# A change to a kernel

A Trainium2 kernel in raw Bass. Each change is traced through the code before it is run; then its result is given, and at the end why.

## The inputs

From the reference program:

~~~python
kernel_name = 'mk_hybrid_d1_jaxref_r8_9f1d19'
~~~

The reference program's inputs, by name, type and shape:

~~~text
L0_attn_a_x: float32 [4, 512, 256]
L0_attn_a_Wq: float32 [256, 256]
L0_attn_a_bq: float32 [256]
L0_attn_a_Wk: float32 [256, 256]
L0_attn_a_bk: float32 [256]
L0_attn_a_Wv: float32 [256, 256]
L0_attn_a_bv: float32 [256]
L0_attn_a_Wo: float32 [256, 256]
L0_attn_a_bo: float32 [256]
L0_attn_b_Wv: float32 [256, 256]
L0_attn_b_Wg: float32 [256, 256]
L0_attn_b_bg: float32 [256]
L0_attn_b_Wq: float32 [256, 256]
L0_attn_b_bq: float32 [256]
L0_attn_b_Wo: float32 [256, 256]
L0_ffn_W1: float32 [1024, 256]
L0_ffn_W2: float32 [256, 1024]
L0_ffn_W3: float32 [1024, 256]
~~~

## The kernel

This version passes the check below. Parts that the changes do not touch are left out, as marked.

~~~python
from contextlib import ExitStack
import concourse.bass as bass
from concourse import mybir
F32 = mybir.dt.float32
F32R = mybir.dt.float32r
ALU = mybir.AluOpType
ACT = mybir.ActivationFunctionType
AX = mybir.AxisListType
P = 128
BATCH, SEQ, D = 4, 512, 256
HEADS, HD = 16, 16
HID = 1024
TT = SEQ // P
KD = D // P
GROUPS = 4
GH = HEADS // GROUPS
PAIRS = HEADS // 2
FT = HID // P
STEPS = PAIRS * TT
LEAD = 13
LAST_GROUP = BATCH * GROUPS
TAIL = 2 * (STEPS * BATCH - LEAD)
TAIL_BANKS = (2, 4, 5, 3, 0, 1)
LN_AT = (30, 0)
QK_AT = ((2, 4), (6, 8), (10, 12), (14, 16))
OUT_AT = ((18,), (22, 24))
V_AT = ((20,), (26, 28))
MAX_AT = 5
NORM_AT = (24, 19, 19)
STAT_AT = (18, 12, 12)
PLACE_AT = 29
SPLIT_AT = STEPS - LEAD
HALF = 64
KROWS, MROW = 3 * HD, 3 * HD
ROW_OF = ((0, 0, 1), (0, 1, 0))
LAG = 2
DMA = 16
EPS = 1e-5
DECAY = 0.95
HAD_AT = (16, 17, 26, 28)
FLY_AT = (3, 5, 7, 9, 11)
FILL = 384
MSCALE = float((1.0 - DECAY) ** 0.5)
QI, KI = 0, 1
QDMAS = 6 * DMA
def build(nc, x, wq, wk, wv, wo, bqk_d, bv, bo, mv_, mg, mq, bgq_d, mo, w1, w2, w3, ident_d, had_d, out):
    ctx = ExitStack()
    with ctx:
        def sb(name, shape, dt=F32):
            return ctx.enter_context(nc.sbuf_tensor(name, shape, dt))
        def sem(name):
            return ctx.enter_context(nc.semaphore(name))
        X = sb("X", [P, BATCH * TT, D])
        XNs = sb("XNs", [P, TT, D])
# ... lines 55 to 58 left out
        PR = sb("PR", [P, 8, SEQ])
# ... lines 60 to 64 left out
        OT = sb("OT", [P, SEQ // 32, 32])
# ... lines 66 to 89 left out
        bst = sb("bst", [P, BATCH * TT, 6])
        mom = sb("mom", [P, BATCH * TT, 2])
        veps = sb("veps", [P, BATCH * TT])
        rstd = sb("rstd", [P, BATCH * TT])
        eps = sb("eps", [P, BATCH * TT])
        mhalf = sb("mhalf", [P, BATCH * TT])
        decay = sb("decay", [P, 1])
        spare = sb("spare", [P, 1])
        nmean = sb("nmean", [P, TT])
        PS = ctx.enter_context(nc.psum_tensor("PS", [P, 8, SEQ], F32))
        KQ0, QK0 = 0, 3
        STACK_BANK, REST_BANK, QK_BANK, V_BANK = (2, 6, 7, 0), 1, {2: 6, 3: 2}, (1, 7)
        OB, MB = PS[:, 6, :], PS[:, 7, :]
        def kq_bank(j):
            return KQ0 + j % 3 if j < TAIL else TAIL_BANKS[(j - TAIL) % 6]
        wscr = nc.dram_tensor("weight_scratch", [3, P, KD * HID], F32, kind="Internal").ap()
        W_UP, W_LIN, W_MEM = range(3)
        def parts(slot):
            v = ring[:, :, :, :, :].rearrange("p u q a n -> p (u q a n)")
            n = KD * HID
            return v[:, 2 * slot * n:(2 * slot + 1) * n], v[:, (2 * slot + 1) * n:(2 * slot + 2) * n]
        def quarter(slot, i):
            return tuple(v[:, i * SEQ:(i + 1) * SEQ] for v in parts(slot))
        x_in = [sem(f"x_in{b}") for b in range(BATCH)]
        first_in = [sem(f"first_in{t}") for t in range(TT)]
        first_xns, wq_in, wk_in, centred = (sem(n) for n in ("first_xns", "wq_in", "wk_in", "centred"))
        sbias_set, sbias_in, sbm_done, mask_done, pad_done, first_f = (
            sem(n) for n in ("sbias_set", "sbias_in", "sbm_done", "mask_done", "pad_done", "first_f"))
        swhi_done, swlo_done, rwhi_done, rwlo_done, stk_ready, stk_tmp, stk_done = (
            sem(n) for n in ("swhi_done", "swlo_done", "rwhi_done", "rwlo_done", "stk_ready", "stk_tmp", "stk_done"))
        nmean_done = sem("nmean_done")
        wv_in, wo_in, bias_in, ident_in, const_in, ones_in = (
            sem(n) for n in ("wv_in", "wo_in", "bias_in", "ident_in", "const_in", "ones_in"))
        w2_in = [sem(f"w2_in{h}") for h in range(2)]
        one_done, zero_done, vone_done, pool_init, whi_done, wlo_done, wol_done = (
            sem(n) for n in ("one_done", "zero_done", "vone_done", "pool_init", "whi_done", "wlo_done", "wol_done"))
        had_ready, fly_done, w2h_done, w2l_done = (
            sem(n) for n in ("had_ready", "fly_done", "w2h_done", "w2l_done"))
        bst_done, mom_done, veps_done, rstd_done, xns_ready, lnT_ready, x_f, x_hi, x_lo = (
            sem(n) for n in ("bst_done", "mom_done", "veps_done", "rstd_done", "xns_ready", "lnT_ready", "x_f", "x_hi",
# ... lines 130 to 135 left out
        st_ready, exp_done, av_done, ot_done, rec_done, otn_done, aof_ready, aoh_done, aol_done, wo_ready, x_done = (
            sem(n) for n in ("st_ready", "exp_done", "av_done", "ot_done", "rec_done", "otn_done", "aof_ready",
                             "aoh_done", "aol_done", "wo_ready", "x_done"))
# ... lines 139 to 142 left out
        g_ready, u_ready, sg_done, hf_done, hh_done, hl_done, y_ready = (
            sem(n) for n in ("g_ready", "u_ready", "sg_done", "hf_done", "hh_done", "hl_done", "y_ready"))
# ... lines 145 to 148 left out
        def rows(qk, n_part, blk):
            return [slice(HALF * blk + i, HALF * blk + KROWS, 3) for i, p in enumerate(ROW_OF[qk]) if p == n_part]
        def by_half(v, raw):
            if raw:
                return v.rearrange("p (c k b) -> p c b k", b=2, k=HALF)
            return v.rearrange("p k (c n) -> p (k c) n", n=P).rearrange("p c (b k) -> p c b k", b=2)
        def split_tile(b, n, part):
            t, more = ((qh, AOh), (ql, AOl))[part]
            return more[:, n % 2, :] if b == 0 and n > 1 else t[:, n % 2, :]
        def ring_rows(b, n, part):
            mt, qk = n // 2, n % 2
            return [(ring[r, b % 2, qk, 4 * mt:4 * mt + 4, :].bitcast(F32),
                     split_tile(b, n, part)[HALF * blk:HALF * blk + HALF, :].bitcast(F32))
                    for r in zip(*(rows(qk, part, blk) for blk in range(2))) for blk, r in enumerate(r)]
        def fly_raw(h):
            return (qf, vst)[h][:, :, :].rearrange("p a n -> p (a n)")
        def fly_half(h):
            return (xf, XNs)[h][:, :, :].rearrange("p a n -> p (a n)")
        def hadamard_part(j):
            return qf[:, j, :]
        def stack_weights(part, w):
            return (W2h, W2l)[part][:, 2 * w:2 * w + 2, :]
        def stack_columns(part, w, k):
            v = stack_weights(part, w)[:, k, :].rearrange("p (g n) -> p g n", n=HALF)[:, :, 0:KROWS]
            return v.rearrange("p g (c i) -> p g c i", i=3)
        def raw_columns(w, k):
            return qf[:, w, :].rearrange("p (k m c h b) -> p k m c h b", k=KD, m=2, h=4, b=2)[:, k, 0, :, :, :]
        def raw_stack(w, k):
            v = raw_columns(w, k)[:, :, 0:2, :].rearrange("p c h b -> p (h b) c")
            return v.unsqueeze(3).broadcast_to([P, 4, HD, 3])
        def rest_weights(part):
            return (W2h, W2l)[part][:, 4, :].rearrange("p (k n) -> p k n", k=KD)
        def rest_columns(part, w, k):
            return rest_weights(part)[:, k, HALF * w:HALF * w + HALF].rearrange("p (b c h) -> p b c h", b=2, h=2)
        def raw_rest(w, k):
            return raw_columns(w, k)[:, :, 2:4, :].rearrange("p c h b -> p b c h")
        def stack_tmp(i):
            return (qh[:, 1, :], ql[:, 1, :], AOl[:, 3, :], AOl[:, 2, :])[i]
        def rest_rows(qk, part):
            return [(ring[r, 0, qk, 2:4, :].bitcast(F32),
                     (qh, ql)[part][HALF * qk + 32 * blk:HALF * qk + 32 * blk + 32, 0, :].bitcast(F32))
                    for r in zip(*(rows(qk, part, blk) for blk in range(2))) for blk, r in enumerate(r)]
        def max_copy(S, blk):
            b, g = S // GROUPS, S % GROUPS
            r = HALF * blk + MROW
            return ring[r:r + 2, b % 2, QI, 2 * g:2 * g + 2, :].bitcast(F32), mT[16 * blk:16 * blk + 16, :]
        block = ctx.enter_context(nc.Block())
        @block.sync
        def _(sp):
# ... lines 198 to 224 left out
            def ring_load(b, n):
                for part in range(2):
                    sp.wait_ge((qk_hi, qk_lo)[part], 4 * b + n + 1)
                    for args in ring_rows(b, n, part):
                        sp.dma_start(*args).then_inc(ring_in[n], DMA)
            def max_rows(S):
                sp.wait_ge(mt_ready, S + 1)
                for blk in range(2):
                    sp.dma_start(*max_copy(S, blk)).then_inc(mrow_in, DMA)
            def weights_in(w):
                sp.wait_ge(scr_w[w], (4 if w == W_MEM else 1) * DMA)
                sp.dma_start(parts(w)[1].bitcast(F32), wscr[w, :, :]).then_inc(w_in[w], DMA)
            def layout(w, j, k, src):
                sp.dma_start(wscr[w, :, j * SEQ:(j + k) * SEQ].rearrange("p (k n) -> p k n", k=KD),
                             src.rearrange("(k p) n -> p k n", p=P)).then_inc(scr_w[w], DMA)
# ... lines 240 to 254 left out
            for b in range(BATCH):
                for s in range(STEPS):
# ... lines 257 to 266 left out
                    if s % 8 == MAX_AT:
                        S = (STEPS * b + s + LEAD) // 8 - 1
# ... lines 269 to 296 left out
        def _(pe):
            def mm(dst, lhsT, rhs, start, stop):
                return nc.tensor.matmul(dst, lhsT, rhs, start=start, stop=stop, skip_group_check=True)
            def split_mm(dst, pairs, start=True, stop=True):
                n = 3 * len(pairs)
                ops = [(l, r) for ll, lh, rl, rh in pairs for l, r in ((ll, rh), (lh, rl), (lh, rh))]
                for i, (l, r) in enumerate(ops):
                    last = mm(dst, l, r, start and i == 0, stop and i == n - 1)
                return last
            def ln_transpose(dt, bank):
                for t in range(TT):
                    last = nc.tensor.transpose(bank[:, t * P:(t + 1) * P], XNs[:, t, dt * P:(dt + 1) * P], ident[:, :])
                last.then_inc(lnT_ready, 1)
            def xt(par, kt):
                return xTl[:, par, kt, :], xTh[:, par, kt, :]
# ... lines 312 to 324 left out
            def project_rows(weights, bank, left):
                ops = [(0, 0, 0), (0, 0, 1)] if left else [(1, 1, 0), (0, 1, 0), (1, 1, 1), (0, 1, 1)]
                for i, (lo, r, kt) in enumerate(ops):
                    last = mm(PS[:, bank, :], weights(lo, kt), xt(0, kt)[r], i == 0 and not left, i == 1 and left)
                return last
            def project_stack(i, left):
                p, w = i // 2, i % 2
                last = project_rows(lambda lo, kt: stack_weights(lo, w)[:, kt, p * P:(p + 1) * P], STACK_BANK[i], left)
                if left:
                    last.then_inc(stk_ready, 1)
            def project_rest(left):
                last = project_rows(lambda lo, kt: rest_weights(lo)[:, kt, :], REST_BANK, left)
                if left:
                    last.then_inc(qk_ready, 2)
            def project_v(b, half, part, bank=MB):
                ops = [(t, kt, l, w) for t in range(2) for kt in range(KD) for l, w in ((0, WAh), (1, WAl), (1, WAh))]
                for i in range(6 * part, 6 * part + 6):
                    t, kt, l, w = ops[i]
                    tok = (2 * half + t) * P
                    last = mm(bank[:, t * D:(t + 1) * D], xt(0, kt)[l][:, tok:tok + P], w[:, 2, kt, :],
                              i % 6 == 0, i % 6 == 5)
                if part == 1:
                    last.then_inc(v_ready, 1)
            def out_projection(half, part, bank=MB):
                for t in range(2):
                    ts = slice((2 * half + t) * P, (2 * half + t + 1) * P)
                    last = split_mm(bank[:, t * D:(t + 1) * D],
                                    [(AOl[:, 2 + part, ts], AOh[:, 2 + part, ts], WOl[:, part, :], WOh[:, part, :])],
                                    part == 0 and t == 0, part == 1)
                if part == 1:
                    last.then_inc(wo_ready, 1)
            def score_qk(U, h):
                b, p, t = U // STEPS, U % STEPS // TT, U % TT
                i, blk = 2 * U + h, 1 - h
                r = HALF * blk
                mm(PS[:, QK0 + i % 3, :], ring[r:r + KROWS, b % 2, QI, p, t * P:(t + 1) * P],
                   ring[r:r + KROWS, b % 2, KI, p, :], True, True).then_inc(s1_ready, 1)
            def score_kq(K, h):
                b, S, i = K // STEPS, K // 8, K % 8
                kt, p = i // 2, 2 * (S % GROUPS) + i % 2
                j, r = 2 * K + h, HALF * h
                mm(PS[:, kq_bank(j), :], ring[r:r + MROW + 2, b % 2, KI, p, kt * P:(kt + 1) * P],
                   ring[r:r + MROW + 2, b % 2, QI, p, :], True, True).then_inc(st_ready, 1)
            def wait_qk(U, h):
                if U in (0, 4) and h == 0:
                    pe.wait_ge(stk_done, U // 2 + 2)
                elif (U % 16 == 0 or U == 8) and h == 0:
                    b, mt = U // STEPS, U % STEPS // 16
                    pe.wait_ge(ring_in[2 * mt], QDMAS * (b + 1))
                    pe.wait_ge(ring_in[2 * mt + 1], QDMAS * (b + 1))
                if 2 * U + h >= 3:
                    pe.wait_ge(max_done, 2 * U + h - 2)
# ... lines 377 to 400 left out
            def keep_busy(count, bank, n):
                for _ in range(count):
                    mm(bank[:, 0:n], AOf[:, 0:P], AOf[:, 0:n], True, True)
# ... lines 404 to 457 left out
            def shared_bank(K, b, s):
# ... lines 459 to 466 left out
                if s % 8 == MAX_AT:
                    S = turned // 8 - 1
# ... lines 469 to 526 left out
                if s in V_AT[1] and more:
                    if s == V_AT[1][0] and b:
                        pe.wait_ge(x_done, 2 * b)
                    elif s == V_AT[1][0]:
                        pe.wait_ge(mt_ready, turned // 8)
# ... lines 532 to 544 left out
            def ffn_begin():
                w1h, w1l = (v.rearrange("p (k n) -> p k n", k=KD) for v in parts(W_UP))
                pe.wait_ge(llo_done, 4)
                pe.wait_ge(x_hi, 2 * (BATCH + 1))
                pe.wait_ge(exp_done, 2 * STEPS * BATCH - 3)
                for k in range(KD):
                    mm(PS[:, 0, :], w1l[:, k, 0:P], xTh[:, 0, k, :], k == 0, False)
                    mm(PS[:, 0, :], w1h[:, k, 0:P], xTh[:, 0, k, :], False, False)
            ffn_begin()
            weigh_values(STEPS * BATCH // 2 - 1)
            def attention_out():
                pe.wait_ge(aol_done, 2 * BATCH)
                for half in range(2):
                    for part in range(2):
                        out_projection(half, part, PS[:, 6 + half, :])
            def ffn_chunk(n, f0, par, last, left=None, left_at=0):
                w1h, w1l = (v.rearrange("p (k n) -> p k n", k=KD) for v in parts(W_UP))
                w3h, w3l = (v.rearrange("p (k n) -> p k n", k=KD) for v in parts(W_LIN))
                def down(f):
                    if f == 0:
                        pe.wait_ge(x_done, 2 * (n + BATCH) - 2 * (n == 0))
                    pe.wait_ge(hl_done, FT * f0 + f + 1)
                    for t in range(TT):
                        ts = slice(t * P, (t + 1) * P)
                        dst, first = (PS[:, 4 + t, 0:D], True) if last else \
                            (PS[:, 4 + t // 2, t % 2 * D:(t % 2 + 1) * D], t % 2 == 0)
                        last_ = split_mm(dst, [(AOl[:, f % 4, ts], AOh[:, f % 4, ts], W2l[:, f, :], W2h[:, f, :])],
                                         f == 0 and first, f == FT - 1)
                        if f == FT - 1 and (last or t % 2):
                            last_.then_inc(y_ready, 1)
                pe.wait_ge(x_hi, 2 * (n + BATCH + 1))
                for f in range(FT):
                    fs = slice(f * P, (f + 1) * P)
                    if FT * f0 + f >= 2:
                        pe.wait_ge(hf_done, FT * f0 + f - 1)
                    banks = ((f % 2, w1l, w1h, g_ready), (2 + f % 2, w3l, w3h, u_ready))
                    if f == 0:
                        for bank, wl, wh, ready in banks[n == 0:]:
                            for k in range(KD):
                                mm(PS[:, bank, :], wl[:, k, fs], xTh[:, par, k, :], k == 0, False)
                                mm(PS[:, bank, :], wh[:, k, fs], xTh[:, par, k, :], False, False)
                        for k in range(KD):
                            pe.wait_ge(x_lo, 2 * (n + BATCH) + k + 1)
                            for bank, wl, wh, ready in banks:
                                last_ = mm(PS[:, bank, :], wh[:, k, fs], xTl[:, par, k, :], False, k == KD - 1)
                                if k == KD - 1:
                                    last_.then_inc(ready, 1)
                    for bank, wl, wh, ready in banks[:2 if f else 0]:
                        split_mm(PS[:, bank, :], [(wl[:, k, fs], wh[:, k, fs]) + xt(par, k) for k in range(KD)])\
                            .then_inc(ready, 1)
                    if left and f == left_at:
                        left()
                    if f >= LAG:
                        down(f - LAG)
                    if f == 4 and not last:
                        pe.wait_ge(xns_ready, n + BATCH + 1)
                        if n == 0:
                            pe.wait_ge(x_done, 2 * BATCH)
                        ln_transpose(0, PS[:, 6, :])
                        ln_transpose(1, PS[:, 7, :])
                for f in range(FT - LAG, FT):
                    down(f)
            def memory_phase():
                wh, wl = (v.rearrange("p (w k n) -> p w k n", w=4, k=KD) for v in parts(W_MEM))
                tiles = ((1, bg_ready), (0, bv_ready), (2, bq_ready))
                def products(par, m, w, x_lo_part, x_hi_part, ready=None):
                    ms_ = slice(m * P, (m + 1) * P)
                    ops = [(wt[:, w, k, ms_], xTh[:, par, k, :]) for k in range(KD) for wt in (wl, wh)] * x_hi_part
                    ops += [(wh[:, w, k, ms_], xTl[:, par, k, :]) for k in range(KD)] * x_lo_part
                    for i, (l, r) in enumerate(ops):
                        last = mm(PS[:, 3 * m + w, :], l, r, i == 0 and x_hi_part, i == len(ops) - 1 and x_lo_part)
                    if ready:
                        last.then_inc(ready, 1)
                def load_out(c, m):
                    pe.wait_ge(ll_done, KD * c + m + 1)
                    for t in range(TT):
                        ts = slice(t * P, (t + 1) * P)
                        last = split_mm(PS[:, 6 + t // 2, t % 2 * D:(t % 2 + 1) * D],
                                        [(AOl[:, m, ts], AOh[:, m, ts], wl[:, 3, m, :], wh[:, 3, m, :])],
                                        m == 0 and t % 2 == 0, m == KD - 1)
                        if m == KD - 1 and t % 2:
                            last.then_inc(y_ready, 1)
                pe.wait_ge(x_lo, 2 * (2 * BATCH + 1))
                for w, ready in tiles:
                    products(0, 0, w, True, True, ready)
                pe.wait_ge(x_done, 4 * BATCH)
                for c in range(BATCH):
                    n = BATCH + c
                    for w, ready in tiles:
                        if w == 2:
                            pe.wait_ge(xns_ready, n + BATCH + 1)
                            for dt in range(KD):
                                ln_transpose(dt, PS[:, 6 + dt, :])
                        products(c % 2, 1, w, True, True, ready)
                    pe.wait_ge(x_f, 2 * (n + BATCH + 1))
                    load_out(c, 0)
                    if c < BATCH - 1:
                        pe.wait_ge(x_hi, 2 * (n + BATCH + 2))
                        for w, _ in tiles:
                            products(1 - c % 2, 0, w, False, True)
                        load_out(c, 1)
# ... lines 646 to 660 left out
        def _(act):
            def hi(dst, src, scale=1.0):
                return nc.scalar.activation(dst, src, ACT.Copy, scale=scale)
            def ln_evacuate(L, dt, bank):
                act.wait_ge(lnT_ready, 2 * L + dt + 1)
                act.wait_ge(x_lo, 2 * L - 1 + dt)
                hi(xf[:, dt, :], bank).then_inc(x_f, 1)
            def ln_hi(L, dt, par):
                act.wait_ge(x_f, 2 * (L - 1) + dt + 1)
                hi(xTh[:, par, dt, :], xf[:, dt, :]).then_inc(x_hi, 1)
            def qk_evacuate(b, n):
                act.wait_ge(qk_ready, 4 * b + n + 1)
                act.wait_ge(qk_lo, 4 * b + n - 1)
                nc.scalar.activation(qf[:, n % 2, :], MB, ACT.Identity, bias=bqk[:, n:n + 1]).then_inc(qk_f, 1)
            def qk_split(b, n):
                act.wait_ge(qk_f, 4 * (b - 1) + n + 1)
                act.wait_ge(ring_in[(n + 2) % 4], QDMAS * (b + (n > 1)))
                hi(qh[:, n % 2, :], qf[:, n % 2, :]).then_inc(qk_hi, 1)
            def v_evacuate(b, half, bank=MB):
                act.wait_ge(v_ready, 2 * b + half + 1)
                if b:
                    act.wait_ge(vp_ready, 4 * b)
                hi(vst[:, 2 * half:2 * half + 2, :].rearrange("p t n -> p (t n)"), bank).then_inc(v_copied, 1)
            def max_evacuate(S, bank=MB):
                act.wait_ge(mps_ready, S + 1)
                if S:
                    act.wait_ge(mrow_in, 2 * DMA * S)
                hi(mT[:, :], bank[0:32, 0:P]).then_inc(mt_ready, 1)
# ... lines 689 to 698 left out
            def weights_hi(w):
                act.wait_ge((wq_in, wk_in, wv_in)[w], DMA)
                if w < 2:
                    last = hi(by_half(WAh[:, w, :, :], False), by_half(qf[:, w, :], True))
                else:
                    last = hi(WAh[:, 2, :, :].rearrange("p k n -> p (k n)"), xf[:, 0, :])
                last.then_inc(whi_done, 1)
            def stack_hi(i):
                w, p = i % 2, i // 2
                act.wait_ge(stk_ready, i + 1)
                nc.scalar.activation(stack_tmp(i), PS[:, STACK_BANK[i], :], ACT.Identity, bias=sbm[:, p, w:w + 1],
                                     scale=smask[:, w:w + 1]).then_inc(stk_tmp, 1)
            def first_split(n):
                act.wait_ge(qk_ready, n + 1)
                nc.scalar.activation(qf[:, n % 2, :], PS[:, QK_BANK[n], :], ACT.Identity, bias=bqk[:, n:n + 1])\
                    .then_inc(first_f, 1)
                act.wait_ge(first_f, n - 1)
                hi(split_tile(0, n, 0), qf[:, n % 2, :]).then_inc(qk_hi, 1)
# ... lines 717 to 721 left out
            for dt in range(KD):
                act.wait_ge(lnT_ready, dt + 1)
                hi(xTh[:, 0, dt, :], PS[:, dt, :]).then_inc(x_hi, 1)
            weights_hi(0)
# ... lines 726 to 730 left out
            act.wait_ge(qk_ready, 2)
            nc.scalar.activation(qh[:, 0, :], PS[:, REST_BANK, :], ACT.Identity, bias=rbias[:, :]).then_inc(qk_hi, 2)
            act.wait_ge(qk_hi, 2)
            for i in (1, 0):
# ... lines 735 to 738 left out
            stack_hi(3)
            act.wait_ge(nmean_done, 1)
            act.wait_ge(rstd_done, 2)
            act.wait_ge(lnT_ready, 2)
            for t in range(TT):
                nc.scalar.activation(XNs[:, t, :], X[:, TT + t, :], ACT.Identity, bias=nmean[:, t:t + 1])\
# ... lines 745 to 747 left out
            for t in range(TT):
                c = slice(TT + t, TT + t + 1)
                act.wait_ge(centred, t + 1)
                last = nc.scalar.activation(XNs[:, t, :], XNs[:, t, :], ACT.Copy, scale=rstd[:, c])
            last.then_inc(xns_ready, 1)
            first_split(3)
            v_evacuate(0, 0, PS[:, V_BANK[0], :])
# ... lines 755 to 802 left out
                    if b:
                        act.wait_ge(wo_ready, 2 * b)
                    hi(AOh[:, 2, :], AOf[:, :]).then_inc(aoh_done, 1)
                if b < BATCH - 1:
                    for n in range(4):
                        if s == QK_AT[n][-1] + 1:
                            qk_split(b + 1, n)
            act.wait_ge(aof_ready, 2 * BATCH)
            hi(AOh[:, 3, :], AOf[:, :]).then_inc(aoh_done, 1)
            def ffn_chunk(n, f0, par, last):
                for f in range(FT):
                    act.wait_ge(g_ready, FT * f0 + f + 1)
                    nc.scalar.activation(PR[:, f % 2, :], PS[:, f % 2, :], ACT.Silu).then_inc(sg_done, 1)
                    act.wait_ge(hf_done, FT * f0 + f + 1)
                    if n == 0 and f == 2:
                        act.wait_ge(wo_ready, 2 * BATCH)
                    hi(AOh[:, f % 4, :], PR[:, 2 + f % 2, :]).then_inc(hh_done, 1)
                    if f == 5 and not last:
                        for dt in range(KD):
                            ln_evacuate(n + BATCH + 1, dt, PS[:, 6 + dt, :])
                            ln_hi(n + BATCH + 1, dt, 1 - par)
            def mem_chunk(n, par):
                c0 = n - BATCH
                def sigmoid(dst, bank, bias, ready, m, done):
                    act.wait_ge(ready, KD * c0 + m + 1)
                    nc.scalar.activation(dst, bank, ACT.Sigmoid, bias=bias).then_inc(done, 1)
                def gate(m):
                    sigmoid(PR[:, m, :], PS[:, 3 * m + 1, :], bgq[:, m:m + 1], bg_ready, m, bsg_done)
                def query(m):
                    sigmoid(PR[:, 2 + m, :], PS[:, 3 * m + 2, :], bgq[:, 2 + m:3 + m], bq_ready, m, bsq_done)
                def load_hi(m):
                    act.wait_ge(load_done, KD * c0 + m + 1)
                    hi(AOh[:, m, :], PR[:, 4 + m, :]).then_inc(lh_done, 1)
                gate(0)
                query(0)
                gate(1)
                load_hi(0)
                for dt in range(KD):
                    ln_evacuate(n + BATCH + 1, dt, PS[:, 6 + dt, :])
                for dt in range(KD):
                    ln_hi(n + BATCH + 1, dt, 1 - par)
                query(1)
                load_hi(1)
            act.wait_ge(const_in, 3 * DMA)
            for c in range(BATCH):
                ffn_chunk(c, c, c % 2, False)
            for c in range(BATCH):
                mem_chunk(BATCH + c, c % 2)
            for c in range(BATCH):
                ffn_chunk(2 * BATCH + c, BATCH + c, c % 2, c == BATCH - 1)
        @block.vector
        def _(dve):
            def pause():
                nc.vector.memset(spare[:, :], 0.0)
            def tile_statistics(x_tile, column):
                return nc.vector.bn_stats(bst[:, column, :], X[:, x_tile, :])
            def moments(n0, count, n):
                dve.wait_ge(bst_done, n)
                pause()
                for t in range(count):
                    last = nc.vector.bn_aggr(mom[:, n0 + t, :], bst[:, n0 + t, :])
                last.then_inc(mom_done, 1)
            def statistics(X0, n0, count, n):
                for t in range(count):
                    last = tile_statistics(X0 + t, n0 + t)
                last.then_inc(bst_done, 1)
                moments(n0, count, n)
            def normalise_tile(x_tile, column, t):
                return nc.vector.tensor_scalar(XNs[:, t, :], X[:, x_tile, :], mom[:, column:column + 1, 0],
                                               rstd[:, column:column + 1], ALU.subtract, ALU.mult)
            def normalise(X0, n0, L):
                if L:
                    dve.wait_ge(lnT_ready, 2 * L)
                for t in range(TT):
                    last = normalise_tile(X0 + t, n0 + t, t)
                last.then_inc(xns_ready, 1)
            def lo(dst, src, h):
                return nc.vector.tensor_tensor(dst, src, h.bitcast(F32), ALU.subtract)
            def row_max(U, h):
                S, p, t = U // 8, U // TT % 2, U % TT
                i, blk = 2 * U + h, 1 - h
                dve.wait_ge(s1_ready, i + 1)
                if U % 8 == 0 and h == 0 and S >= 2:
                    dve.wait_ge(ml_done, S - 1)
                nc.vector.tensor_reduce(mxr[:, S % 2, blk, TT * p + t:TT * p + t + 1], PS[:, QK0 + i % 3, :], AX.X,
                                        ALU.max, negate=True).then_inc(max_done, 1)
# ... lines 889 to 896 left out
            moments(0, TT, 1)
            dve.wait_ge(rstd_done, 1)
            for t in range(TT):
                normalise_tile(t, t, t).then_inc(first_xns, 1)
# ... lines 901 to 915 left out
            nc.vector.tensor_tensor(sbm[:, :, :], sbias[:, :, :], smask[:, :].unsqueeze(1).broadcast_to([P, 2, 2]),
                                    ALU.mult).then_inc(sbm_done, 1)
            def stack_rows(i):
                w, p = i % 2, i // 2
                dve.wait_ge(stk_tmp, i + 1)
                nc.vector.scalar_tensor_tensor(ring[:, 0, w, p, :], PS[:, STACK_BANK[i], :], sbias[:, p, w:w + 1],
                                               stack_tmp(i).bitcast(F32), ALU.add, ALU.subtract).then_inc(stk_done, 1)
# ... lines 923 to 941 left out
            def transpose_out(S):
                dve.wait_ge(av_done, 4 * S + 4)
                if S:
                    dve.wait_ge(otn_done, S)
                else:
                    dve.wait_ge(wol_done, 1)
                nc.vector.transpose(OT[:, :, :].rearrange("p a c -> p (a c)"), OB).then_inc(ot_done, 1)
            def reciprocal_sum(S):
                dve.wait_ge(ot_done, S + 1)
                nc.vector.reciprocal(rec[:, :], OT[:, :, HD]).then_inc(rec_done, 1)
            def transpose_back(S):
                dve.wait_ge(otn_done, S + 1)
                if S > 1:
                    dve.wait_ge(aol_done, S // 2)
                nc.vector.transpose(AOf[:, :], OTn[:, :, :].rearrange("p a c -> p (a c)")).then_inc(aof_ready, 1)
            def add_attention(b, half, bank=MB):
                dve.wait_ge(wo_ready, 2 * b + half + 1)
                dve.wait_ge(bo_added, b + 1)
                v = X[:, TT * b + 2 * half:TT * b + 2 * half + 2, :].rearrange("p t n -> p (t n)")
                nc.vector.tensor_tensor(v, v, bank, ALU.add).then_inc(x_done, 1)
            def w_split_hi(w, i):
                if i == 0:
                    dve.wait_ge(w_in[w], DMA)
                h, raw = quarter(w, i)
                nc.vector.tensor_copy(h, raw.bitcast(F32)).then_inc(lhi_done, 1)
                if w == W_LIN:
                    dve.wait_ge(lhi_done, 4 * w + i + 1)
                    lo(raw, raw.bitcast(F32), h).then_inc(lin_done, 1)
            for K in range(STEPS * BATCH):
# ... lines 971 to 978 left out
                S = K // 8 - 1
# ... lines 980 to 988 left out
                if b < BATCH - 1 and STAT_AT[b] <= s < STAT_AT[b] + 4:
# ... lines 990 to 992 left out
                    elif t == 0:
                        dve.wait_ge(x_done, 2)
                    done = tile_statistics(TT * c + t, TT * c + t)
                    if t == 3:
# ... lines 997 to 999 left out
                if b == BATCH - 1 and s in [k + 1 for k in HAD_AT[2:]]:
                    j = HAD_AT.index(s - 1)
                    h, l = (v[:, 2 * j:2 * j + 2, :].rearrange("p f n -> p (f n)") for v in (W2h, W2l))
                    dve.wait_ge(had_ready, j + 1)
                    nc.vector.tensor_scalar(h, MB, 1.0 / HID ** 0.5, None, ALU.mult).then_inc(w2h_done, 1)
                    dve.wait_ge(w2h_done, j + 1)
                    dve.wait_ge(w2l_done, j)
                    nc.vector.scalar_tensor_tensor(l, MB, 1.0 / HID ** 0.5, h.bitcast(F32), ALU.mult, ALU.subtract)\
                        .then_inc(w2l_done, 1)
                if b == BATCH - 1 and SPLIT_AT <= s < SPLIT_AT + 8:
                    w_split_hi((s - SPLIT_AT) // 4, (s - SPLIT_AT) % 4)
            S = LAST_GROUP - 1
            transpose_out(S)
            reciprocal_sum(S)
            transpose_back(S)
            def prepare(n, X0):
                statistics(X0, 0, TT, n + 6)
            def ffn_chunk(n, f0, c4, X0, last, split_mem=False, prepared=False):
                for f in range(FT):
                    dve.wait_ge(u_ready, FT * f0 + f + 1)
                    dve.wait_ge(sg_done, FT * f0 + f + 1)
                    nc.vector.tensor_tensor(PR[:, 2 + f % 2, :], PR[:, f % 2, :], PS[:, 2 + f % 2, :], ALU.mult)\
                        .then_inc(hf_done, 1)
                    dve.wait_ge(hh_done, FT * f0 + f + 1)
                    lo(AOl[:, f % 4, :], PR[:, 2 + f % 2, :], AOh[:, f % 4, :]).then_inc(hl_done, 1)
                    if f == 1 and n == 0:
                        for half in range(2):
                            add_attention(BATCH - 1, half, PS[:, 6 + half, :])
                    if f == 1 and not last and not prepared:
                        dve.wait_ge(x_done, 2 * (n + BATCH) - 2 * (n == 0))
                        pause()
                        prepare(n, X0)
                    if f == 3 and not last:
                        dve.wait_ge(rstd_done, n + 6)
                        normalise(X0, 0, n + BATCH + 1)
                    if split_mem and f == 5:
                        dve.wait_ge(w_in[W_MEM], DMA)
                        h, raw = quarter(W_MEM, n)
                        nc.vector.tensor_copy(h, raw.bitcast(F32)).then_inc(mem_hi, 1)
                    if split_mem and f == 6:
                        dve.wait_ge(mem_hi, n + 1)
                        lo(raw, raw.bitcast(F32), h).then_inc(mem_lo, 1)
                if last:
                    for t in range(TT):
                        dve.wait_ge(y_ready, 2 * n + t + 1)
                        nc.vector.tensor_tensor(X[:, c4 + t, :], X[:, c4 + t, :],
                                                PS[:, 4 + t, 0:D], ALU.add).then_inc(x_done, 1)
                else:
                    add_output(n, c4, 4)
            def add_output(n, c4, bank):
                for half in range(2):
                    dve.wait_ge(y_ready, 2 * n + half + 1)
                    v = X[:, c4 + 2 * half:c4 + 2 * half + 2, :].rearrange("p t n -> p (t n)")
                    nc.vector.tensor_tensor(v, v, PS[:, bank + half, :], ALU.add).then_inc(x_done, 1)
            def mem_chunk(n, c4, X0, X1):
                c0 = n - BATCH
                for m in range(KD):
                    dve.wait_ge(bsg_done, KD * c0 + m + 1)
                    dve.wait_ge(bv_ready, KD * c0 + m + 1)
                    store, mem = PR[:, 4 + m, :], PR[:, 6 + m, :]
                    nc.vector.scalar_tensor_tensor(store, PS[:, 3 * m, :], MSCALE, PR[:, m, :], ALU.mult, ALU.mult)\
                        .then_inc(bst2_done, 1)
                    dve.wait_ge(bst2_done, KD * c0 + m + 1)
                    nc.vector.tensor_tensor_scan(mem, decay[:, 0:1].broadcast_to([P, SEQ]), store, 0.0, ALU.mult, ALU.add)\
                        .then_inc(scan_done, 1)
                    if m == 0:
                        dve.wait_ge(rstd_done, n + 6)
                        normalise(X0, 0, n + BATCH + 1)
                    dve.wait_ge(scan_done, KD * c0 + m + 1)
                    dve.wait_ge(bsq_done, KD * c0 + m + 1)
                    nc.vector.scalar_tensor_tensor(store, mem, MSCALE, PR[:, 2 + m, :], ALU.mult, ALU.mult)\
                        .then_inc(load_done, 1)
                    dve.wait_ge(lh_done, KD * c0 + m + 1)
                    lo(AOl[:, m, :], store, AOh[:, m, :]).then_inc(ll_done, 1)
                    if m:
                        dve.wait_ge(x_done, 2 * (n + BATCH))
                        pause()
                        prepare(n + 1, X1)
                add_output(n, c4, 6)
            for c in range(BATCH):
                ffn_chunk(c, c, TT * c, TT * ((c + 1) % BATCH), False, True)
            dve.wait_ge(x_done, 4 * BATCH)
            prepare(BATCH, TT)
            for c in range(BATCH):
                mem_chunk(BATCH + c, TT * c, TT * ((c + 1) % BATCH), TT * ((c + 2) % BATCH))
            for c in range(BATCH):
                ffn_chunk(2 * BATCH + c, BATCH + c, TT * c, TT * ((c + 1) % BATCH), c == BATCH - 1, False, c == 0)
        @block.gpsimd
        def _(pool):
            def reciprocal_deviation(n0, count, n):
                pool.wait_ge(mom_done, n)
                nc.gpsimd.tensor_tensor(veps[:, n0:n0 + count], mom[:, n0:n0 + count, 1], eps[:, n0:n0 + count], ALU.add)\
                    .then_inc(veps_done, 1)
                pool.wait_ge(veps_done, n)
                nc.gpsimd.tensor_tensor(rstd[:, n0:n0 + count], veps[:, n0:n0 + count], mhalf[:, n0:n0 + count], ALU.pow)\
                    .then_inc(rstd_done, 1)
            def lo(dst, src, h):
                return nc.gpsimd.tensor_tensor(dst, src, h.bitcast(F32), ALU.subtract)
            def normalise_tile(x_tile, column, t):
                return nc.gpsimd.tensor_scalar(XNs[:, t, :], X[:, x_tile, :], mom[:, column:column + 1, 0],
                                               rstd[:, column:column + 1], ALU.subtract, ALU.mult)
            def x_lo_part(L, dt, par):
                pool.wait_ge(x_hi, 2 * L + dt + 1)
                lo(xTl[:, par, dt, :], xf[:, dt, :], xTh[:, par, dt, :]).then_inc(x_lo, 1)
            def qk_lo_part(b, n):
                pool.wait_ge(qk_hi, 4 * b + n + 1)
                lo(ql[:, n % 2, :], qf[:, n % 2, :], qh[:, n % 2, :]).then_inc(qk_lo, 1)
            def split_max(S):
                pool.wait_ge(max_done, 16 * (S + 1))
                if S:
                    pool.wait_ge(mps_ready, S)
                m = mxr[:, S % 2, :, :]
                nc.gpsimd.tensor_copy(ms[:, :, 0, :].bitcast(F32R), m).then_inc(mh_done, 1)
                pool.wait_ge(mh_done, S + 1)
                nc.gpsimd.tensor_tensor(ms[:, :, 1, :].bitcast(F32R), m, ms[:, :, 0, :], ALU.subtract).then_inc(ml_done, 1)
            def place_values(b, g):
                pool.wait_ge(v_copied, 2 * b + 2)
                if b:
                    pool.wait_ge(av_done, 16 * b + 4 * g - 12)
                cs = slice(g * GH * HD, (g + 1) * GH * HD)
                nc.gpsimd.tensor_tensor(Vp[:, :, GH * g:GH * (g + 1), 0:HD],
                                        vst[:, :, cs].rearrange("p t (h c) -> p t h c", c=HD),
                                        bvt[:, cs].rearrange("p (h c) -> p h c", c=HD).unsqueeze(1)
                                        .broadcast_to([P, TT, GH, HD]), ALU.add).then_inc(vp_ready, 1)
            def divide(S):
                pool.wait_ge(rec_done, S + 1)
                if S > 1 and S % 2 == 0:
                    pool.wait_ge(aof_ready, S // 2)
                c = HD * (S % 2)
                nc.gpsimd.tensor_tensor(OTn[:, :, c:c + HD], OT[:, :, 0:HD],
                                        rec[:, :].unsqueeze(2).broadcast_to([P, SEQ // 32, HD]), ALU.mult)\
                    .then_inc(otn_done, 1)
            def output_lo(n):
                pool.wait_ge(aoh_done, n)
                lo(AOl[:, 2 + (n - 1) % 2, :], AOf[:, :], AOh[:, 2 + (n - 1) % 2, :]).then_inc(aol_done, 1)
            def fly(first, second, total, difference):
                nc.gpsimd.tensor_tensor(total, first, second, ALU.add)
                nc.gpsimd.tensor_tensor(difference, first, second, ALU.subtract).then_inc(fly_done, 1)
            def add_bo(b):
                pool.wait_ge(*((xns_ready, b) if b else (first_xns, TT)))
                v = X[:, TT * b:TT * (b + 1), :]
                nc.gpsimd.tensor_tensor(v, v, bot[:, :].unsqueeze(1).broadcast_to([P, TT, D]), ALU.add).then_inc(bo_added, 1)
            nc.gpsimd.memset(mhalf[:, :], -0.5)
            nc.gpsimd.memset(eps[:, :], EPS).then_inc(pool_init, 1)
            nc.gpsimd.memset(Vp[:, :, :, HD:HD + 1], 1.0).then_inc(pool_init, 1)
            for part in range(2):
                v = (W2h, W2l)[part][:, 0:4, :].bitcast(F32).rearrange("p f n -> p (f n)")\
                    .rearrange("p (g n) -> p g n", n=HALF)[:, :, KROWS:]
                last = nc.gpsimd.memset(v, 0.0)
            last.then_inc(pad_done, 1)
            nc.gpsimd.memset(Vp[:, :, :, HD + 1:], 0.0).then_inc(vone_done, 1)
            pool.wait_ge(pool_init, 2)
            reciprocal_deviation(0, TT, 1)
# ... lines 1153 to 1170 left out
            reciprocal_deviation(TT, TT, 2)
            pool.wait_ge(mom_done, 2)
            nc.gpsimd.tensor_scalar(nmean[:, :], mom[:, TT:2 * TT, 0], -1.0, None, ALU.mult).then_inc(nmean_done, 1)
            def first_lo(n):
                pool.wait_ge(qk_hi, n + 1)
                lo(split_tile(0, n, 1), qf[:, n % 2, :], split_tile(0, n, 0)).then_inc(qk_lo, 1)
# ... lines 1177 to 1186 left out
            for K in range(STEPS * BATCH):
# ... lines 1188 to 1212 left out
                if b == BATCH - 1 and s in FLY_AT:
# ... lines 1214 to 1218 left out
                    elif i == 2:
                        pool.wait_ge(lnT_ready, 2 * (BATCH + 1))
                        pool.wait_ge(w2_in[1], DMA)
                    else:
# ... lines 1223 to 1238 left out
                if b < BATCH - 1 and NORM_AT[b] <= s < NORM_AT[b] + TT:
                    t, c = s - NORM_AT[b], (b + 2) % BATCH
                    if t == 0:
                        pool.wait_ge(rstd_done, (3, 4, 5)[b])
                        pool.wait_ge(lnT_ready, 2 * (b + 2))
                    done = normalise_tile(TT * c + t, TT * c + t, t)
                    if t == TT - 1:
                        done.then_inc(xns_ready, 1)
                if s == 12:
                    add_bo(b)
                if b == BATCH - 1 and SPLIT_AT <= s < SPLIT_AT + 4:
                    n = s - SPLIT_AT
                    pool.wait_ge(lhi_done, n + 1)
                    h, raw = quarter(W_UP, n)
                    lo(raw, raw.bitcast(F32), h).then_inc(llo_done, 1)
            divide(LAST_GROUP - 1)
            output_lo(2 * BATCH)
            def prepare(n, par):
                reciprocal_deviation(0, TT, n + 6)
                for dt in range(KD):
                    x_lo_part(n + BATCH + 1, dt, 1 - par)
            for n in range(3 * BATCH - 1):
                prepare(n, n % 2)
def kernel(**inputs):
    import numpy as np
    import concourse.bacc as bacc
    from concourse import mybir as mb
    from concourse.bass_utils import run_bass_kernel_spmd as run
    a = {k.split("_", 1)[1]: np.asarray(v) for k, v in inputs.items()}
    order = np.arange(D).reshape(2, HEADS // 2, HD).transpose(0, 2, 1).reshape(-1)
    wo = np.zeros((GROUPS, GH, 32, D), np.float32)
    wo[:, :, :HD, :] = a["attn_a_Wo"].T.reshape(GROUPS, GH, HD, D)
    bqk = np.stack([a["attn_a_bq"][order].reshape(KD, P), a["attn_a_bk"][order].reshape(KD, P)], 1).reshape(2 * KD, P).T
    bgq = np.concatenate([a["attn_b_bg"].reshape(KD, P), a["attn_b_bq"].reshape(KD, P)]).T
    had = np.ones((1, 1), np.float32)
    while had.shape[0] < P:
        had = np.block([[had, had], [had, -had]])
    arrays = {
        "x": a["attn_a_x"], "wq": a["attn_a_Wq"].T[:, order], "wk": a["attn_a_Wk"].T[:, order],
        "wv": a["attn_a_Wv"].T, "wo": wo.reshape(GROUPS, P, D), "bqk_d": bqk, "bgq_d": bgq, "bv": a["attn_a_bv"], "bo": a["attn_a_bo"],
        "mv_": a["attn_b_Wv"], "mg": a["attn_b_Wg"], "mq": a["attn_b_Wq"], "mo": a["attn_b_Wo"], "w1": a["ffn_W1"].T, "w2": a["ffn_W2"].T,
        "w3": a["ffn_W3"].T, "ident_d": np.eye(P, dtype=np.float32), "had_d": had.astype(np.float32),
    }
    arrays = {k: np.ascontiguousarray(v) for k, v in arrays.items()}
    nc = bacc.Bacc("TRN2", target_bir_lowering=False, num_devices=1)
    args = {k: nc.dram_tensor(f"in_{k}", v.shape, mb.dt.from_np(v.dtype), kind="ExternalInput").ap()
            for k, v in arrays.items()}
    args["out"] = nc.dram_tensor("out_0", [BATCH, SEQ, D], F32, kind="ExternalOutput").ap()
    build(nc, **args)
    got = run(nc, [{f"in_{k}": v for k, v in arrays.items()}], core_ids=[0])
    return got.results[0]["out_0"]
~~~

## The check

Each version is built for the chip and then run in the instruction-level simulator with its race detector on. The run must end, and the outputs must be finite and agree with the reference within bounds. A version can fail by a data race, a semaphore race, a deadlock, NaN or inf, wrong values, a read of memory that it has not written, or a refusal by the build. The simulator fills memory that was never written with NaN and refuses most reads of bytes that still belong to an earlier tile. The race detector takes semaphore waits and drains, with what follows from them, as order. Queue order serves between TensorE's matmuls and transposes, except in the row-tile case below; on another engine it does not order a compute instruction's write after an earlier compute instruction's read, whatever the distance. It also counts as data races, when nothing orders them, two engines on one PSUM bank and 32-partition quadrant, reads included; two matmuls from different row tiles of one tiling mode into one bank and quadrant; and two Pool instructions in which different Q7 cores both read or both write the same 16 partitions, the cores being counted from each operand's start partition. A wait on an engine's compute instruction covers its earlier compute instructions. Most reads of SBUF or PSUM bytes last written under another tensor's name are refused, padding included.

## Change 1, to the kernel above

~~~diff
--- before.py
+++ after.py
@@ -96,6 +96,7 @@
         decay = sb("decay", [P, 1])
         spare = sb("spare", [P, 1])
         nmean = sb("nmean", [P, TT])
+        nmem = sb("nmem", [P, BATCH * TT])
         PS = ctx.enter_context(nc.psum_tensor("PS", [P, 8, SEQ], F32))
         KQ0, QK0 = 0, 3
         STACK_BANK, REST_BANK, QK_BANK, V_BANK = (2, 6, 7, 0), 1, {2: 6, 3: 2}, (1, 7)
@@ -117,7 +118,7 @@
             sem(n) for n in ("sbias_set", "sbias_in", "sbm_done", "mask_done", "pad_done", "first_f"))
         swhi_done, swlo_done, rwhi_done, rwlo_done, stk_ready, stk_tmp, stk_done = (
             sem(n) for n in ("swhi_done", "swlo_done", "rwhi_done", "rwlo_done", "stk_ready", "stk_tmp", "stk_done"))
-        nmean_done = sem("nmean_done")
+        nmean_done, nmem_done, mem_centred = (sem(n) for n in ("nmean_done", "nmem_done", "mem_centred"))
         wv_in, wo_in, bias_in, ident_in, const_in, ones_in = (
             sem(n) for n in ("wv_in", "wo_in", "bias_in", "ident_in", "const_in", "ones_in"))
         w2_in = [sem(f"w2_in{h}") for h in range(2)]
@@ -809,6 +810,20 @@
                             qk_split(b + 1, n)
             act.wait_ge(aof_ready, 2 * BATCH)
             hi(AOh[:, 3, :], AOf[:, :]).then_inc(aoh_done, 1)
+            def centre(L, c, n):
+                act.wait_ge(lnT_ready, 2 * L)
+                act.wait_ge(nmem_done, n + 1)
+                for t in range(TT):
+                    i = TT * c + t
+                    nc.scalar.activation(XNs[:, t, :], X[:, i, :], ACT.Identity, bias=nmem[:, i:i + 1])\
+                        .then_inc(mem_centred, 1)
+            def scale(c, n):
+                act.wait_ge(rstd_done, n + 10)
+                act.wait_ge(mem_centred, TT * (n + 1))
+                for t in range(TT):
+                    i = TT * c + t
+                    last_ = nc.scalar.activation(XNs[:, t, :], XNs[:, t, :], ACT.Copy, scale=rstd[:, i:i + 1])
+                last_.then_inc(xns_ready, 1)
             def ffn_chunk(n, f0, par, last):
                 for f in range(FT):
                     act.wait_ge(g_ready, FT * f0 + f + 1)
@@ -817,10 +832,14 @@
                     if n == 0 and f == 2:
                         act.wait_ge(wo_ready, 2 * BATCH)
                     hi(AOh[:, f % 4, :], PR[:, 2 + f % 2, :]).then_inc(hh_done, 1)
+                    if n == BATCH - 1 and f == 6:
+                        scale(1, 0)
                     if f == 5 and not last:
                         for dt in range(KD):
                             ln_evacuate(n + BATCH + 1, dt, PS[:, 6 + dt, :])
                             ln_hi(n + BATCH + 1, dt, 1 - par)
+                        if n == BATCH - 1:
+                            centre(2 * BATCH + 1, 1, 0)
             def mem_chunk(n, par):
                 c0 = n - BATCH
                 def sigmoid(dst, bank, bias, ready, m, done):
@@ -843,6 +862,10 @@
                     ln_hi(n + BATCH + 1, dt, 1 - par)
                 query(1)
                 load_hi(1)
+                if c0 < BATCH - 1:
+                    c = (c0 + 2) % BATCH
+                    centre(n + BATCH + 2, c, c0 + 1)
+                    scale(c, c0 + 1)
             act.wait_ge(const_in, 3 * DMA)
             for c in range(BATCH):
                 ffn_chunk(c, c, c % 2, False)
@@ -1012,8 +1035,8 @@
             transpose_out(S)
             reciprocal_sum(S)
             transpose_back(S)
-            def prepare(n, X0):
-                statistics(X0, 0, TT, n + 6)
+            def prepare(n, X0, columns=0):
+                statistics(X0, columns, TT, n + 6)
             def ffn_chunk(n, f0, c4, X0, last, split_mem=False, prepared=False):
                 for f in range(FT):
                     dve.wait_ge(u_ready, FT * f0 + f + 1)
@@ -1029,9 +1052,12 @@
                         dve.wait_ge(x_done, 2 * (n + BATCH) - 2 * (n == 0))
                         pause()
                         prepare(n, X0)
+                    if n == BATCH - 1 and f in (4, 5):
+                        pause()
+                        prepare(f, (f - 3) * TT, (f - 3) * TT)
                     if f == 3 and not last:
                         dve.wait_ge(rstd_done, n + 6)
-                        normalise(X0, 0, n + BATCH + 1)
+                        normalise(X0, X0 if prepared else 0, n + BATCH + 1)
                     if split_mem and f == 5:
                         dve.wait_ge(w_in[W_MEM], DMA)
                         h, raw = quarter(W_MEM, n)
@@ -1051,7 +1077,7 @@
                     dve.wait_ge(y_ready, 2 * n + half + 1)
                     v = X[:, c4 + 2 * half:c4 + 2 * half + 2, :].rearrange("p t n -> p (t n)")
                     nc.vector.tensor_tensor(v, v, PS[:, bank + half, :], ALU.add).then_inc(x_done, 1)
-            def mem_chunk(n, c4, X0, X1):
+            def mem_chunk(n, c4, X1):
                 c0 = n - BATCH
                 for m in range(KD):
                     dve.wait_ge(bsg_done, KD * c0 + m + 1)
@@ -1062,26 +1088,21 @@
                     dve.wait_ge(bst2_done, KD * c0 + m + 1)
                     nc.vector.tensor_tensor_scan(mem, decay[:, 0:1].broadcast_to([P, SEQ]), store, 0.0, ALU.mult, ALU.add)\
                         .then_inc(scan_done, 1)
-                    if m == 0:
-                        dve.wait_ge(rstd_done, n + 6)
-                        normalise(X0, 0, n + BATCH + 1)
                     dve.wait_ge(scan_done, KD * c0 + m + 1)
                     dve.wait_ge(bsq_done, KD * c0 + m + 1)
                     nc.vector.scalar_tensor_tensor(store, mem, MSCALE, PR[:, 2 + m, :], ALU.mult, ALU.mult)\
                         .then_inc(load_done, 1)
                     dve.wait_ge(lh_done, KD * c0 + m + 1)
                     lo(AOl[:, m, :], store, AOh[:, m, :]).then_inc(ll_done, 1)
-                    if m:
+                    if m and c0 < BATCH - 1:
                         dve.wait_ge(x_done, 2 * (n + BATCH))
                         pause()
-                        prepare(n + 1, X1)
+                        prepare(n + 2, X1, X1)
                 add_output(n, c4, 6)
             for c in range(BATCH):
                 ffn_chunk(c, c, TT * c, TT * ((c + 1) % BATCH), False, True)
-            dve.wait_ge(x_done, 4 * BATCH)
-            prepare(BATCH, TT)
             for c in range(BATCH):
-                mem_chunk(BATCH + c, TT * c, TT * ((c + 1) % BATCH), TT * ((c + 2) % BATCH))
+                mem_chunk(BATCH + c, TT * c, TT * ((c + 3) % BATCH))
             for c in range(BATCH):
                 ffn_chunk(2 * BATCH + c, BATCH + c, TT * c, TT * ((c + 1) % BATCH), c == BATCH - 1, False, c == 0)
         @block.gpsimd
@@ -1253,12 +1274,30 @@
                     lo(raw, raw.bitcast(F32), h).then_inc(llo_done, 1)
             divide(LAST_GROUP - 1)
             output_lo(2 * BATCH)
-            def prepare(n, par):
+            def deviation(n, c):
+                reciprocal_deviation(TT * c, TT, n)
+                pool.wait_ge(mom_done, n)
+                nc.gpsimd.tensor_scalar(nmem[:, TT * c:TT * (c + 1)], mom[:, TT * c:TT * (c + 1), 0], -1.0, None, ALU.mult)\
+                    .then_inc(nmem_done, 1)
+            def left_over(n):
+                for dt in range(KD):
+                    x_lo_part(n + BATCH + 1, dt, 1 - n % 2)
+            for n in range(BATCH):
                 reciprocal_deviation(0, TT, n + 6)
-                for dt in range(KD):
-                    x_lo_part(n + BATCH + 1, dt, 1 - par)
-            for n in range(3 * BATCH - 1):
-                prepare(n, n % 2)
+                if n == BATCH - 1:
+                    deviation(10, 1)
+                left_over(n)
+            deviation(11, 2)
+            for c in range(BATCH):
+                left_over(BATCH + c)
+                if c < 2:
+                    deviation(12 + c, (c + 3) % BATCH)
+                elif c == 2:
+                    reciprocal_deviation(TT, TT, 14)
+            for n in range(2 * BATCH, 3 * BATCH - 1):
+                if n > 2 * BATCH:
+                    reciprocal_deviation(0, TT, n + 6)
+                left_over(n)
 def kernel(**inputs):
     import numpy as np
     import concourse.bacc as bacc
~~~

### Trace

1. The hunks, in order.
 - A new SBUF tensor `nmem` [P, 16]; new semaphores `nmem_done` and `mem_centred`.
 - ScalarE gains `centre` and `scale`, which write `XNs` and raise `xns_ready`. They are called in FFN chunk n=3 (f=5, f=6) and at the end of memory chunks c0=0..2.
 - VectorE `prepare` takes a column base. Chunk n=3 prepares at f=4 and f=5, and `normalise` uses columns X0 when `prepared`.
 - VectorE `mem_chunk` loses `dve.wait_ge(rstd_done, n + 6)` and `normalise(...)` (with its `lnT_ready` wait). Its `prepare` moves one chunk further ahead and is skipped in the last.
 - The `prepare(BATCH, TT)` before the memory loop goes, with its `x_done` wait of 16.
 - Pool gains `deviation` and `left_over`, and its loop is split in three. TensorE code is not edited.

2. Do the statistics counts still match? VectorE `prepare` targets are 6, 7, 8, 9 for FFN n=0..3, then `prepare(4, 4, 4)` gives 10 and `prepare(5, 8, 8)` gives 11. Memory chunks give 12 (X1=12), 13 (X1=0) and 14 (X1=4). The last FFN gives 15 and 16. Pool runs 6..9, 10, 11, 12 (c=3), 13 (c=0), 14 (columns 4..7), 15, 16. Tiles and columns agree each time. `nmem_done` reaches 1, 2, 3, 4 for batches 1, 2, 3, 0, and `centre` waits n+1 with c = 1, 2, 3, 0. `scale` waits `rstd_done` 10, 11, 12, 13. The counts match.

3. Is X final when the statistics read it? At n=3, f=1 VectorE waits `x_done` 14, which is 8 for attention plus 6 for FFN n=0..2, so batches 1 and 2 are final at f=4 and f=5. Target 12 waits 16 (batch 3 done). Target 13 waits 18 (memory batch 0 done). Target 14 waits 20 (memory batch 1 done). ScalarE's read of X in `centre` follows `nmem_done`, which follows `mom_done`, so it is ordered after those writes.

4. Is there a cycle at n=3? ScalarE at f=5 waits `nmem_done` 1. Pool needs `mom_done` 10, raised by VectorE at f=4, which needs `hh_done` for f=4, already raised. Pool's `left_over(3)` comes after `deviation(10, 1)` and needs `x_hi` 17 and 18, which ScalarE raises before `centre`. In the memory phase, `centre(10, 2, 1)` waits `lnT_ready` 20, raised by TensorE in c=0 before its load outputs. No cycle appears.

5. Are the small tensors overwritten too early? `mom` columns 4..7 are read by Pool for target 10 and rewritten for target 14. ScalarE waited `nmem_done` 1 before raising the `bsg_done` that VectorE waits for, so this is ordered. `rstd` columns 4..7 are read by `scale(1, 0)`; Pool's later wait on `x_hi` for L=9 covers that read. `veps` is covered by the later `veps_done` waits. `mem_centred` orders the in-place scale after the centring. Each `nmem` column is written once, before its `nmem_done`. All operands are SBUF fp32 with [P,1] bias and scale. These close.

6. `xns_ready`: VectorE raises 5..8, ScalarE raises 9..12, VectorE resumes at 13 with L=13 after `lnT_ready` 26. TensorE waits 9, 10, 11, 12 in memory chunks c=0..3 and 13 in FFN n=8. ScalarE's write to `XNs` waits for the preceding transposes: `lnT_ready` 18, 20, 22, 24. `XNs` itself is safe, and the raisers are separated by dependency.

7. What else did the removed `normalise` order? In `memory_phase`, at w == 2, TensorE does `pe.wait_ge(xns_ready, n + BATCH + 1)` and then `ln_transpose(dt, PS[:, 6 + dt, :])`, writing banks 6 and 7. Those banks also hold the output of `load_out`, `PS[:, 6 + t // 2, ...]`, read by VectorE in `add_output(n, c4, 6)`. Before the change, `xns_ready` 10 came from VectorE's `normalise` in chunk c0=1, after `add_output` of chunk c0=0 on the same engine. The wait therefore also covered the reads of banks 6 and 7.

8. Now for c=1. `xns_ready` 10 comes from ScalarE's `scale(2, 1)` at the end of chunk c0=0. Its waits are `lnT_ready` 20, `nmem_done` 2, `rstd_done` 11 and `mem_centred` 8. The statistics behind 11 were made in FFN n=3, f=5. None follows `add_output(4, 0, 6)`.

9. Does another printed TensorE wait cover it? After `load_out(0, 1)`, whose `ll_done` 2 precedes VectorE's `prepare(6, 12, 12)` and `add_output`, the next printed waits are only `xns_ready` 10 at c=1. `x_hi` 20 comes from ScalarE's evacuation of L=9. An `x_lo` wait for L=9 would reach Pool's `left_over(4)`, before `deviation(12, 3)`, so it would not cover the output addition either. `pe.wait_ge(x_done, 4 * BATCH)` stands before the loop and covers FFN only.

10. The later trips. At c=2, `xns_ready` 11 depends on `mom_done` 12, in VectorE's chunk c0=0, but the reader is `add_output` of c0=1. At c=3, `xns_ready` 12 depends on `mom_done` 13, whose `x_done` wait of 18 covers only memory batch 0, but the reader is c0=2. All three trips lack the order.

11. Part of `memory_phase` after `load_out(c, 1)` is left out, so an `x_done` wait there cannot be excluded. No hunk adds one, and the old code did not need it. The Trainium skill's PSUM page says that a TensorE write and a VectorE access to one bank and quadrant must be kept apart by a semaphore, since the hardware does not arbitrate. The memory is the same 128 partitions of banks 6 and 7, so both an overwrite-before-read and a bank conflict are possible.

12. Would it show as wrong values first? VectorE has four `bn_stats`, four `bn_aggr` and two additions left, while TensorE has many matmuls before the transposes, so the data may come out right by timing. The missing order remains whichever way the timing falls.

13. Weighing: counts, deadlock, operands and initialisation close. The one fault is the lost `add_output`-to-transpose order on PSUM banks 6 and 7, first at c=1. It should be reported as a data race, with the left-out lines the only reservation.

Verdict before the run: it fails with a data race (chance of passing: 13 in 100).

### Result

The version failed with a data race.

~~~text
PsumBankConflict: PSUM bank conflict (core 0): PE WRITE(PS) and the earlier DVE READ(PS) both use PSUM bank 6, partitions 0-31, and nothing orders them: the earlier instruction is DVE instruction #562 and engine PE is only synchronized with DVE instructions through #551.
Prior Instruction I-6664 : DVE TensorTensor wait:S[y_ready]>=9 out=[dt.float32@X_set:[[4096, 128], [1, 512]]] in=[dt.float32@X_set:[[4096, 128], [1, 512]], dt.float32@PS_set+3072:[[4096, 128], [1, 512]]] op=AluOpType.add  update:S[x_done]++1
Current Instruction I-3191 :  PE Matmult wait:S[xns_ready]>=10 out=[dt.float32@PS_set+3072:[[4096, 128], [1, 128]]] in=[dt.float32@ident_set:[[128, 128], [1, 128]], dt.float32@XNs_set:[[1024, 128], [1, 128]]] start_tensor_calc=True stop_tensor_calc=True is_transpose=True tile_size=(128, 128) tile_position=(0, 0) 
~~~

## Trying a fix

Steps 7 to 9 found this fault. The message's TensorE write waiting `xns_ready` 10 is the c=1 transpose into bank 6; the VectorE read waiting `y_ready` 9 is `add_output(4, 0, 6)`, instruction 562, while TensorE is synchronized only through 551. Step 10 adds c=2 and c=3.

~~~diff
--- before.py
+++ after.py
@@ -634,4 +634,5 @@
                     for w, ready in tiles:
                         if w == 2:
+                            pe.wait_ge(x_done, 2 * (n + BATCH))
                             pe.wait_ge(xns_ready, n + BATCH + 1)
                             for dt in range(KD):
~~~

The new wait counts 16, 18, 20 and 22 of `x_done` at c=0..3, so both additions of the preceding memory chunk have read banks 6 and 7 before the transposes write. Those additions need only earlier `load_out` matmuls and statistics whose waits are already met, so no cycle appears; later `x_done` increments follow the wait. `down(0)` already waits 24 in FFN n=8. The remaining risk is a second lost order among `XNs`, `mom` and `rstd`, or in left-out lines. Chance of passing: 88 in 100.

The patched version passed the check.

The run confirms that the patched version passes; it was not run on a chip. The wait cures the fault and restores an order the kernel had before the change; at c=0 it repeats the 16 awaited before the loop. TensorE gives up starting these transposes before the preceding additions end. ScalarE's `scale` could instead wait `x_done` `2 * (n + BATCH) + 2` in `mem_chunk`, untested. The wait's effect at c=2 and c=3 was not tested alone.

## Why change 1 failed

The deciding rule is the check's, and the Trainium skill's PSUM page agrees: two engines on one bank and quadrant need a semaphore between them. Before the change, queue position on VectorE protected these lines: `normalise` of one memory chunk stood after `add_output` of the chunk before, and its `xns_ready` covered both. A chip could collide or lose the output when the accesses overlap or swap; that timing is not run.

The trace in hindsight. The forecast was right, and steps 7 to 10 decided it. The counts of steps 2, 3 and 6 hold when recounted. Step 11 left a doubt over unprinted lines of `memory_phase`; the message settles it for c=1. The trips c=2 and c=3 of step 10 did not show in the failing run, which stopped at c=1; the patched version waits for 20 and 22 there. Step 12's guess about timing stays not run. The patched version showed no second fault.

To carry over. When a change moves the instruction that raises a semaphore to another engine, list what the old raiser's earlier instructions protected, PSUM bank reads included, and check each later waiter for that lost order.
